# Row-pooling sort: both groups handled in one instruction per compare, two edge copies per merge, and a high/low block layout for the keys

A Trainium2 kernel in raw Bass, reviewed for correctness before it was run.

## The reference

~~~python
import numpy as np
import jax
import jax.numpy as jnp
def _softmax(x, axis=-1):
    return jax.nn.softmax(x, axis=axis)
def _gelu(x):
    return jax.nn.gelu(x, approximate=True)
def _silu(x):
    return jax.nn.silu(x)
def _sigmoid(x):
    return jax.nn.sigmoid(x)
def _layernorm(x, axis=-1, eps=1e-5):
    m = jnp.mean(x, axis=axis, keepdims=True)
    v = jnp.var(x, axis=axis, keepdims=True)
    return (x - m) / jnp.sqrt(v + eps)
def _scatter_add(tgt, idx, src, axis=0):
    return tgt.at[idx].add(src)
def _segment_sum(src, seg, n):
    return jax.ops.segment_sum(src, seg, n)
kernel_name = 'mk_metaformer_d1_conv_nhwc256_391ef7'
def setup_inputs(seed: int = 0):
    np.random.seed(seed)
    _w = jnp.asarray
    def _rec_inputs():
        import jax
        import jax.numpy as jnp
        _gk = jax.random.key(seed)
        x = -6.817e-05 + 0.9999 * jax.random.normal(jax.random.fold_in(_gk, 1), (4, 64, 64, 256), jnp.float32)
        return x
    x = _rec_inputs()
    def _L0_conv_setup():
        import jax, jax.numpy as jnp
        import numpy as np
        NB_POOLS = 256
        key = jax.random.key(seed)
        x = jax.random.normal(key, (4, 64, 64, 256), dtype=jnp.float32)
        return {'x': x}
    _L0_conv_all = _L0_conv_setup()
    _L0_conv_in = {k: v for k, v in _L0_conv_all.items() if k in ()}
    del _L0_conv_all
    def _L0_ffn_setup():
        import jax, jax.numpy as jnp
        import numpy as np
        B, N, D = (16, 4096, 256)
        NUM_EXPERTS, TOP_K, HEADS = (4, 2, 4)
        N_EDGES = 1048576
        LN_EPS = 1e-05
        def _layernorm(x, g, b):
            mu = x.mean(-1, keepdims=True)
            var = ((x - mu) ** 2).mean(-1, keepdims=True)
            return (x - mu) * jax.lax.rsqrt(var + LN_EPS) * g + b
        def _forward(x, edge_index, W_gat, att_src, att_dst, b_gat, ln_gamma, ln_beta, W1, b1, W2, b2):
            Bc, Nc, Dc = x.shape
            M = Bc * Nc
            x_flat = x.reshape(M, Dc)
            h = (x_flat @ W_gat).reshape(M, HEADS, NUM_EXPERTS)
            loops = jnp.arange(M, dtype=edge_index.dtype)
            src = jnp.concatenate([edge_index[0], loops])
            dst = jnp.concatenate([edge_index[1], loops])
            a_src = (h * att_src).sum(-1)
            a_dst = (h * att_dst).sum(-1)
            e = jax.nn.leaky_relu(a_src[src] + a_dst[dst], negative_slope=0.2)
            e_max = jax.ops.segment_max(e, dst, num_segments=M)
            ee = jnp.exp(e - e_max[dst])
            denom = jax.ops.segment_sum(ee, dst, num_segments=M)
            alpha = ee / (denom[dst] + 1e-16)
            msg = h[src] * alpha[:, :, None]
            agg = jax.ops.segment_sum(msg, dst, num_segments=M).reshape(M, HEADS * NUM_EXPERTS) + b_gat
            scores = _layernorm(agg, ln_gamma, ln_beta).reshape(M, HEADS, NUM_EXPERTS).mean(1)
            scores = scores.reshape(Bc, Nc, NUM_EXPERTS)
            topk_s, topk_i = jax.lax.top_k(scores, TOP_K)
            w = jax.nn.softmax(topk_s, axis=-1)
            out = jnp.zeros_like(x)
            for ei in range(NUM_EXPERTS):
                g = jnp.where(topk_i == ei, w, 0.0).sum(-1)
                hh = jax.nn.gelu(x @ W1[ei] + b1[ei], approximate=False)
                out = out + g[..., None] * (hh @ W2[ei] + b2[ei])
            return out
        key = jax.random.key(seed)
        ks = jax.random.split(key, 8)
        s = 0.05
        return {'x': jax.random.normal(ks[0], (B, N, D), jnp.float32), 'W_gat': jax.random.normal(ks[1], (D, HEADS * NUM_EXPERTS), jnp.float32) * s, 'att_src': jax.random.normal(ks[2], (HEADS, NUM_EXPERTS), jnp.float32) * s, 'att_dst': jax.random.normal(ks[3], (HEADS, NUM_EXPERTS), jnp.float32) * s, 'b_gat': jnp.zeros((HEADS * NUM_EXPERTS,), jnp.float32), 'ln_gamma': jnp.ones((HEADS * NUM_EXPERTS,), jnp.float32), 'ln_beta': jnp.zeros((HEADS * NUM_EXPERTS,), jnp.float32), 'W1': jax.random.normal(ks[4], (NUM_EXPERTS, D, 2 * D), jnp.float32) * s, 'b1': jnp.zeros((NUM_EXPERTS, 2 * D), jnp.float32), 'W2': jax.random.normal(ks[5], (NUM_EXPERTS, 2 * D, D), jnp.float32) * s, 'b2': jnp.zeros((NUM_EXPERTS, D), jnp.float32), 'edge_index': jax.random.randint(ks[6], (2, N_EDGES), 0, B * N, jnp.int32)}
    _L0_ffn_all = _L0_ffn_setup()
    _L0_ffn_in = {k: v for k, v in _L0_ffn_all.items() if k in ('W_gat', 'att_src', 'att_dst', 'b_gat', 'ln_gamma', 'ln_beta', 'W1', 'b1', 'W2', 'b2', 'edge_index', )}
    del _L0_ffn_all
    return {
        "x": x,
        "L0_ffn_W_gat": _L0_ffn_in["W_gat"],
        "L0_ffn_att_src": _L0_ffn_in["att_src"],
        "L0_ffn_att_dst": _L0_ffn_in["att_dst"],
        "L0_ffn_b_gat": _L0_ffn_in["b_gat"],
        "L0_ffn_ln_gamma": _L0_ffn_in["ln_gamma"],
        "L0_ffn_ln_beta": _L0_ffn_in["ln_beta"],
        "L0_ffn_W1": _L0_ffn_in["W1"],
        "L0_ffn_b1": _L0_ffn_in["b1"],
        "L0_ffn_W2": _L0_ffn_in["W2"],
        "L0_ffn_b2": _L0_ffn_in["b2"],
        "L0_ffn_edge_index": _L0_ffn_in["edge_index"],
    }
def reference(x, L0_ffn_W_gat, L0_ffn_att_src, L0_ffn_att_dst, L0_ffn_b_gat, L0_ffn_ln_gamma, L0_ffn_ln_beta, L0_ffn_W1, L0_ffn_b1, L0_ffn_W2, L0_ffn_b2, L0_ffn_edge_index):
    import jax
    import jax.numpy as jnp
    def _L0_conv_ref(x):
        import jax, jax.numpy as jnp
        import numpy as np
        NB_POOLS = 256
        B, H, W, F = x.shape
        M = H * W
        x3 = x.reshape(B, M, F)
        corr = jnp.einsum('bmf,bnf->bmn', x3, x3) / F
        s = -jnp.sort(-corr, axis=-1)
        ranks = jnp.round(jnp.linspace(1.0, M - 1, NB_POOLS)).astype(jnp.int32)
        pooled = jnp.take(s, ranks, axis=-1)
        return pooled.reshape(B, H, W, NB_POOLS)
    def _L0_ffn_ref(x, W_gat, att_src, att_dst, b_gat, ln_gamma, ln_beta, W1, b1, W2, b2, edge_index):
        import jax, jax.numpy as jnp
        import numpy as np
        B, N, D = (16, 4096, 256)
        NUM_EXPERTS, TOP_K, HEADS = (4, 2, 4)
        N_EDGES = 1048576
        LN_EPS = 1e-05
        def _layernorm(x, g, b):
            mu = x.mean(-1, keepdims=True)
            var = ((x - mu) ** 2).mean(-1, keepdims=True)
            return (x - mu) * jax.lax.rsqrt(var + LN_EPS) * g + b
        def _forward(x, edge_index, W_gat, att_src, att_dst, b_gat, ln_gamma, ln_beta, W1, b1, W2, b2):
            Bc, Nc, Dc = x.shape
            M = Bc * Nc
            x_flat = x.reshape(M, Dc)
            h = (x_flat @ W_gat).reshape(M, HEADS, NUM_EXPERTS)
            loops = jnp.arange(M, dtype=edge_index.dtype)
            src = jnp.concatenate([edge_index[0], loops])
            dst = jnp.concatenate([edge_index[1], loops])
            a_src = (h * att_src).sum(-1)
            a_dst = (h * att_dst).sum(-1)
            e = jax.nn.leaky_relu(a_src[src] + a_dst[dst], negative_slope=0.2)
            e_max = jax.ops.segment_max(e, dst, num_segments=M)
            ee = jnp.exp(e - e_max[dst])
            denom = jax.ops.segment_sum(ee, dst, num_segments=M)
            alpha = ee / (denom[dst] + 1e-16)
            msg = h[src] * alpha[:, :, None]
            agg = jax.ops.segment_sum(msg, dst, num_segments=M).reshape(M, HEADS * NUM_EXPERTS) + b_gat
            scores = _layernorm(agg, ln_gamma, ln_beta).reshape(M, HEADS, NUM_EXPERTS).mean(1)
            scores = scores.reshape(Bc, Nc, NUM_EXPERTS)
            topk_s, topk_i = jax.lax.top_k(scores, TOP_K)
            w = jax.nn.softmax(topk_s, axis=-1)
            out = jnp.zeros_like(x)
            for ei in range(NUM_EXPERTS):
                g = jnp.where(topk_i == ei, w, 0.0).sum(-1)
                hh = jax.nn.gelu(x @ W1[ei] + b1[ei], approximate=False)
                out = out + g[..., None] * (hh @ W2[ei] + b2[ei])
            return out
        return _forward(x, edge_index, W_gat, att_src, att_dst, b_gat, ln_gamma, ln_beta, W1, b1, W2, b2)
    def _gn(v, G=32, eps=1e-5):
        B_, H_, W_, C_ = v.shape
        g = v.reshape(B_, H_, W_, G, C_ // G)
        m = jnp.mean(g, axis=(1, 2, 4), keepdims=True)
        s = jnp.var(g, axis=(1, 2, 4), keepdims=True)
        return ((g - m) / jnp.sqrt(s + eps)).reshape(v.shape)
    def _ln_c(v, eps=1e-6):
        m = jnp.mean(v, axis=-1, keepdims=True)
        s = jnp.var(v, axis=-1, keepdims=True)
        return (v - m) / jnp.sqrt(s + eps)
    def _ln_t(v, eps=1e-5):
        m = jnp.mean(v, axis=-1, keepdims=True)
        s = jnp.var(v, axis=-1, keepdims=True)
        return (v - m) / jnp.sqrt(s + eps)
    def _to_tokens(v):
        B_, H_, W_, C_ = v.shape
        return v.reshape(B_, H_ * W_, C_)
    def _from_tokens(t, like):
        return t.reshape(like.shape)
    x = x + _L0_conv_ref(_ln_c(x))
    t = _to_tokens(x)
    t = t + _L0_ffn_ref(_ln_t(t), L0_ffn_W_gat, L0_ffn_att_src, L0_ffn_att_dst, L0_ffn_b_gat, L0_ffn_ln_gamma, L0_ffn_ln_beta, L0_ffn_W1, L0_ffn_b1, L0_ffn_W2, L0_ffn_b2, L0_ffn_edge_index)
    x = _from_tokens(t, x)
    return x
_drawn_inputs = setup_inputs
def setup_inputs(seed=0):
    import zlib
    import numpy as np
    out = dict(_drawn_inputs(seed))
    spreads = {'L0_ffn_b_gat': (0.0, 0.1),
     'L0_ffn_ln_gamma': (1.0, 0.2),
     'L0_ffn_ln_beta': (0.0, 0.1),
     'L0_ffn_b1': (0.0, 0.1),
     'L0_ffn_b2': (0.0, 0.1)}
    factors = {}
    for name, (base, spread) in spreads.items():
        noise = np.random.default_rng([zlib.crc32(name.encode()), seed]).standard_normal(out[name].shape)
        drawn = base * np.exp(spread * noise) if base else spread * noise
        out[name] = jnp.asarray(drawn.astype(out[name].dtype))
    for name, factor in factors.items():
        out[name] = (out[name] * factor).astype(out[name].dtype)
    return out
~~~

## The kernel before

This version passed the check below.

Parts that the change does not touch are left out, as marked.

~~~python
import numpy as np
import concourse.bass as bass
from concourse import mybir
F32 = mybir.dt.float32
BF16 = mybir.dt.bfloat16
I32 = mybir.dt.int32
ALU = mybir.AluOpType
ACT = mybir.ActivationFunctionType
AX = mybir.AxisListType
P = 128
IMAGES, SIDE, D = 4, 64, 256
M = SIDE * SIDE
TOKENS = IMAGES * M
TILES = TOKENS // P
PAIRS = TILES // 2
PAIRS_OF_IMAGE = M // P // 2
DC = D // P
BANK = 512
CORR_CHUNKS = M // BANK
EXPERTS, HEADS, HID = 4, 4, 512
HC = HID // P
GAT = HEADS * EXPERTS
TAB = HEADS + GAT + HEADS
LN_C_EPS, LN_T_EPS, LN_G_EPS = 1e-6, 1e-5, 1e-5
EDGES = 1048576
ECOLS = EDGES // P
ECHUNK = 512
EQ = 4
CHUNK = EQ * P
MAX_CHUNKS = EDGES // CHUNK + TILES
CHUNK_COLS = (MAX_CHUNKS + 8 + P - 1) // P
CAPACITY = CHUNK_COLS * P * CHUNK
SENTINEL = 255
BIG = float(2 ** 21)
MASKED = -1.0e30
SUPER = P
GROUPS = SUPER // 4
SCAT = 128
SCAT_SEMS = 8
SUM_SLOTS = 4
RING_GROUPS, LAG = 4, 2
HI_AT = 7 * M + M // 2
LOW_AT = HI_AT + (ECOLS + SUPER) // 2
C_IDENT, C_RANK, C_ONES, C_IOTA = 0, P, 2 * P, 3 * P
C_DIAG = 5 * P
C_FOLD = C_DIAG + 64
C_CID = C_FOLD + 16
C_WINDOW = C_CID + CHUNK_COLS
C_BEFORE = C_WINDOW + 2 * P - 1
C_PICK = C_BEFORE + 3 * GROUPS
C_LIFT = C_PICK + GROUPS
C_MEET = C_LIFT + 1
C_ALL = C_MEET + 1
C_NET = C_ALL
WIRES = P
HALF = WIRES // 2
UNIT_GROUPS = 4
SLOTS = 2
# ... lines 59 to 112 left out
def plan_matrices(plan, before, inside):
    out = []
    for how, layer, block in plan:
# ... lines 116 to 124 left out
        else:
            f, g = inside if how == "full" else inside[::-1]
            values = (0, 1) if block is not no_block else (0,)
            m = [matrix(before, [x for r in range(2) for x in in_rows(before, (f, g), (r, c))],
                        [x for r in values for x in in_rows(layer, (block, g), (r, c))],
                        layer == halving(2 * WIRES, WIRES)) for c in range(2)]
            inside = (block, g)
        assert all((x == m[0]).all() for x in m)
        if how == "tile":
            out.append(np.concatenate([m[0], m[0]]))
        elif how == "swapped":
            out.append(np.concatenate([np.concatenate([m[0][r:r + HALF]] * 2) for r in (0, HALF)], 1))
        else:
# ... lines 138 to 140 left out
LAYERS = [[(side + a, side + z) for side in (0, WIRES) for a, z in layer] for layer in layers()]
UP_TO_32 = len(LAYERS) - 7
SORT_PLAN = ([("corr", LAYERS[0], by_64)] + [("tile", x, by_64) for x in LAYERS[1:UP_TO_32]]
             + [("swapped", LAYERS[UP_TO_32], by_bit0)] + [("tile", x, by_bit0) for x in LAYERS[UP_TO_32 + 1:-2]])
LAST_PLAN = [("tile", LAYERS[-2], by_bit0), ("swapped", LAYERS[-1], no_block)]
MERGE_PLAN = ([("full", LAYERS[-2], by_bit3), ("tile", LAYERS[-1], by_bit3),
# ... lines 147 to 150 left out
LAST_NET = plan_matrices(LAST_PLAN, SORTED_16, INSIDE)[0]
MERGE_NET = plan_matrices(MERGE_PLAN, SORTED_16, INSIDE)[0]
WIRES_NET = matrix(LAYERS[-1], in_rows(LAYERS[-1], (no_block, by_side), (0, 0)), [(1, w, w) for w in range(WIRES)],
                   False)
NETS = SORT_NET + [WIRES_NET] + LAST_NET + MERGE_NET
NET_AT = [sum(m.shape[1] for m in NETS[:n]) for n in range(len(NETS) + 1)]
NET_COLS = NET_AT[-1]
def ticks_of_round(plan, first):
    wires = len(SORT_PLAN)
    at = [NET_AT[n] for n in list(range(wires)) + list(range(first, first + len(plan)))]
    out = [(how, a, layer == halving(2 * WIRES, WIRES)) for (how, layer, _), a in zip(SORT_PLAN + plan, at)]
    return out + [("wires", NET_AT[wires], False)]
MERGED_ROUNDS = 1
LO = MERGED_ROUNDS * SLOTS * UNIT_GROUPS * WIRES
ROUNDS = M // WIRES // UNIT_GROUPS // SLOTS
FRONT = [ticks_of_round(MERGE_PLAN, len(SORT_PLAN) + 1 + len(LAST_PLAN)) if j < MERGED_ROUNDS else
         ticks_of_round(LAST_PLAN, len(SORT_PLAN) + 1) for j in range(ROUNDS)]
TICK_OF = [(j, t) for j in range(ROUNDS) for t in range(len(FRONT[j]))]
PER_PAIR = len(TICK_OF)
LAST_FIRST = PER_PAIR - len(FRONT[-1]) + 1
C_TOTAL = C_NET + NET_COLS
# ... lines 172 to 190 left out
def sort_stages():
    out, p = [], WIRES
    while p < M:
        k = p
        while k >= 1:
            out.append((p, k))
            k //= 2
        p *= 2
    return out
STAGES = sort_stages()
N_STAGES = len(STAGES)
SPARSE = 4
N_FULL = N_STAGES - SPARSE
N_CARRIED = sum(k < p for p, k in STAGES[:N_FULL])
FIRST_MERGE = sum(p == WIRES for p, _ in STAGES)
def compared(buf, p, k):
    v = buf.rearrange("p (n b) -> p n b", b=2 * p)
    if k == p:
        return v[:, :, 0:p], v[:, :, p:2 * p]
    m = v[:, :, k:2 * p - k].rearrange("p n (g two i) -> p n g two i", two=2, i=k)
    return m[:, :, :, 0, :], m[:, :, :, 1, :]
def carried_over(buf, p, k):
    m = 2 * p // k
    return buf.rearrange("p (n m k) -> p n m k", m=m, k=k)[:, :, 0::m - 1, :]
def kept_before(s):
    return sum(k < p for p, k in STAGES[:min(s, N_FULL)])
RANKS = [int(r) for r in np.round(np.linspace(1.0, M - 1, D))]
STEP = 16
def runs_of(positions):
    at = set(positions)
    out = []
    for q in sorted(at):
        if q - STEP not in at:
            n = 1
            while q + STEP * n in at:
                n += 1
            out.append((q % STEP, q // STEP, q // STEP + n - 1))
    return out
def together(runs, k, other):
    steps = {b[0] - a[0] for a, b in zip(runs, runs[1:])} or {0}
    if len(steps) > 1 or min(steps) < 0 or len({(r + other) // STEP for r, _, _ in runs}) > 1:
        return None
    best = None
    for apart in range(0, 80) if len(runs) > 1 else [0]:
        first = min(lo - n * apart for n, (_, lo, _) in enumerate(runs))
        length = max(hi - n * apart for n, (_, _, hi) in enumerate(runs)) - first + 1
        inside = all(k <= (first + n * apart + m) * STEP + r < M - k
                     for n, (r, _, _) in enumerate(runs) for m in (0, length - 1))
        if inside and (best is None or length < best[5]):
            best = (runs[0][0], min(steps), first, apart, len(runs), length)
    return best
WORTH = 48
def operations(positions, k, other):
    left, out = sorted(runs_of(positions), key=lambda run: run[1:]), []
    while left:
        best = ([left[0]], together(left[:1], k, other), 0)
        for step in range(1, STEP):
            for taken in range(2, len(left) + 1):
                runs = [left[0]]
                for run in left[1:]:
                    if len(runs) < taken and run[0] == runs[-1][0] + step:
                        runs.append(run)
                way = together(runs, k, other) if len(runs) == taken else None
                if way:
                    extra = way[4] * way[5] - sum(hi - lo + 1 for _, lo, hi in runs)
                    gain = WORTH * (len(runs) - 1) - extra
                    if gain > best[2]:
                        best = (runs, way, gain)
# ... lines 259 to 270 left out
LARGER, SMALLER, KEPT = sparse_stages()
SPARSE_OPS = {k: (operations(LARGER[k], k, k), operations(SMALLER[k], k, -k)) for k in (8, 4, 2)}
RANK_OPS = [[together([run], 1, 0) for run in runs_of(kind[1])] for kind in (LARGER, SMALLER)]
TOP = 1 << (SPARSE - 1)
assert all(RANKS.index(q) == q // STEP for q in RANKS) and KEPT[1] == {M - 1} and KEPT[2] <= KEPT[TOP]
BROUGHT = {8: sorted(KEPT[8]), 4: sorted(KEPT[4] - KEPT[2]), 2: []}
class Tally:
# ... lines 278 to 289 left out
def build(nc, x, w_gat, att_src, att_dst, b_gat, ln_gamma, ln_beta, w1, b1, w2, b2, edges, consts, out):
    sb = nc.alloc_sbuf_tensor
    sem = nc.alloc_semaphore
    def scratch(name, shape, dt=F32):
        return nc.dram_tensor(name, shape, dt, kind="Internal").ap()
# ... lines 295 to 326 left out
    psum = nc.alloc_psum_tensor("psum", [P, 8, BANK], F32)
# ... lines 328 to 366 left out
def prepare(nc, b):
# ... lines 368 to 410 left out
    N_E = ECOLS // ECHUNK // 2
    SUBS = ECHUNK // 64
    N_X = TILES // 8
    with nc.Block() as block:
# ... lines 415 to 451 left out
        def _(dve):
# ... lines 453 to 472 left out
            STEPS = 5
            with dve.Fori(0, N_E) as i:
                for s in range(2):
# ... lines 476 to 492 left out
                    for u in range(SUBS):
                        h = u % 2
                        dve.wait_ge(hot_used, k * SUBS + max(u - 1, 0))
                        cols = slice(u * 64, u * 64 + 64)
                        nc.vector.tensor_tensor(hot16[h], hi4[:, cols].unsqueeze(2).broadcast_to([P, 64, 16]),
# ... lines 498 to 506 left out
            X_STEPS = 7
# ... lines 508 to 576 left out
def rank(nc, b):
    sem, carve, psum = b.sem, b.carve, b.psum
    RING = 4 * RING_GROUPS
    PAIR_OF_HOTS = 2 * SUPER * P
# ... lines 581 to 623 left out
    SUPERS = ECOLS // SUPER
# ... lines 625 to 630 left out
    with nc.Block() as block:
        @block.vector
        def _(dve):
# ... lines 634 to 646 left out
            t.then(nc.vector.tensor_tensor(starts, ends, chunks, ALU.subtract))
            nc.vector.tensor_scalar(carry[:, 0, :], starts, float(CHUNK), None, ALU.mult).then_inc(base_ready, 1)
            t.then(nc.vector.tensor_scalar(loops_f[:, 1:2], ends[:, P - 1:P], float(SUM_SLOTS - 1), float(SUM_SLOTS),
                                           ALU.add, ALU.max))
# ... lines 651 to 657 left out
            t.then(nc.vector.tensor_reduce(tile_f, before, AX.X, ALU.add))
            nc.vector.tensor_scalar(tile_i, tile_f, float(TILES - 1), None, ALU.min).then_inc(small_made, 1)
            def one_hot(slot, n, super_):
                for j in range(4 * n, 4 * n + 4):
# ... lines 662 to 681 left out
            with dve.Fori(0, SUPERS // 2) as i:
                for s in range(2):
# ... lines 684 to 692 left out
                    for g in range(GROUPS):
# ... lines 694 to 697 left out
                        nc.vector.tensor_reduce(places[:, bass.ds(k * SUPER + g * 4, 4)],
                                                psum[:, g % 4, :].rearrange("p (q c) -> p q c", c=P), AX.X,
                                                ALU.max).then_inc(rank_used, 1)
                        if g == 1:
                            add_gone(k)
# ... lines 703 to 714 left out
        def _(pe):
# ... lines 716 to 718 left out
            pe.wait_ge(base_ready, 1)
            def count(slot, g, bank):
                for j in range(4 * g, 4 * g + 4):
                    last = nc.tensor.matmul(psum[:, bank, 0:P], window[:, P - 1 - j:2 * P - 1 - j], hot[slot][:, j, :],
# ... lines 723 to 742 left out
            def ranks(k, s, first):
                bases(k, s)
                pe.wait_ge(digit_step, (k + 1) * 5)
                for g in range(GROUPS):
                    hs = hot[s][:, 4 * g:4 * g + 4, :]
                    out = psum[:, g % 4, :]
                    if not first or g >= 4:
                        pe.wait_ge(rank_used, k * GROUPS + (g - 3) if g >= 3 else k * GROUPS - (3 - g))
                    nc.tensor.matmul(out, pick[:, g:g + 1].broadcast_to([3 * GROUPS, P]),
# ... lines 752 to 782 left out
        def _(act):
            def steps_of(super_, s):
                if not isinstance(super_, int):
                    act.wait_ge(step_ready, super_ * GROUPS)
                nc.scalar.activation(low_s[s], low_all[:, bass.ds(super_ * SUPER, SUPER)], ACT.Copy).then_inc(
                    low_copied, 1)
                act.wait_ge(low_copied, super_ + 1)
                for g in range(GROUPS):
                    n = super_ * GROUPS + g
                    if not (isinstance(n, int) and n < RING_GROUPS):
                        act.wait_ge(gone_used, n - (RING_GROUPS - 1))
                    for j in range(4 * g, 4 * g + 4):
# ... lines 795 to 798 left out
            with act.Fori(0, SUPERS // 2) as i:
                for s in range(2):
                    k = i * 2 + s
                    act.wait_ge(count_ready, k + 1)
                    act.wait_ge(carry_sum_ready, k)
                    nc.scalar.activation(count_bf, psum[:, 4, 0:P], ACT.Copy).then_inc(count_copied, 1)
                    act.wait_ge(carry_sum_ready, k + 1)
                    nc.scalar.activation(carry[0:1, 1 - s, :], psum[0:1, 7, 0:P], ACT.Copy).then_inc(carry_ready, 1)
                    steps_of(k + 1, 1 - s)
        @block.sync
        def _(sp):
            sp.wait_ge(small_made, 1)
            with nc.allow_non_contiguous_dma("a few words"):
                sp.dma_start(b.chunk_tile_d.rearrange("q p -> p q"), tile_i).then_inc(small_out, 16)
            sp.dma_start(b.loops_d[:, :], loops_i[0:1, :]).then_inc(small_out, 16)
            for n in range(4):
                sp.wait_ge(place_made, n + 1)
                sp.dma_start(b.place_d[:, n * quarter:(n + 1) * quarter], place_i[:, n % 2, :]).then_inc(
                    place_out[n % 2], 16)
            sp.wait_ge(small_out, 32)
            for s in range(2):
                sp.wait_ge(place_out[s], 32)
def pool_rows(nc, b):
    sem, carve, psum, sb = b.sem, b.carve, b.psum, b.sb
    half = [[b.arena[:, (2 * n + g) * M:(2 * n + g + 1) * M] for g in range(2)] for n in range(2)]
    fresh = [b.arena[:, (4 + g) * M:(5 + g) * M] for g in range(2)]
    fresh_v = b.arena[:, 4 * M:6 * M].rearrange("p (g m) -> p g m", g=2)
    both = [b.arena[:, 2 * n * M:2 * (n + 1) * M].rearrange("p (g m) -> p g m", g=2) for n in range(2)]
    rows = sb("rows", [P, DC, 2 * P], F32)
    z = [sb(f"z{s}", [P, UNIT_GROUPS, 2 * P], F32) for s in range(SLOTS)]
    pooled = sb("pooled", [P, 2, D], F32)
    x2 = sb("x2", [P, 2, D], F32)
    tn = pooled
    tt = sb("tt", [P, DC, 2 * P], F32)
    tab = sb("tab", [P, 2, TAB], F32)
    hid = sb("hid", [P, HC, 2 * P], F32)
    ys = sb("ys", [P, 2, D], F32)
    stat = sb("stat", [P, 2, 6], F32)
    mv = sb("mv", [P, 2, 2], F32)
    std = sb("std", [P, 2], F32)
    var = sb("var", [P, 2], F32)
    rs = sb("rs", [P, 2], F32)
    rt = sb("rt", [P, 2], F32)
    word_s = sb("word_s", [P, 2, SCAT], I32)
    place_s = sb("place_s", [P, 2, SCAT], I32)
    hk_in, rows_in, weight_in = sem("hk_in"), sem("rows_in"), sem("ffn_weight_in")
    fe_ready = [sem(f"fe_ready{s}") for s in range(SLOTS)]
    fe_copied = [sem(f"fe_copied{s}") for s in range(SLOTS)]
    sorted_ = [sem(f"sorted{g}") for g in range(2)]
    carried = [sem(f"carried{g}") for g in range(2)]
    tailed = sem("tailed")
    resid_in, x2_ready, x2_out = sem("resid_in"), sem("x2_ready"), sem("x2_out")
    std_ready, tn_ready, tn_turned, tt_ready = sem("std2_ready"), sem("tn_ready"), sem("tn_turned"), sem("tt_ready")
    tab_ready, tab_copied, tab_out = sem("tab_ready"), sem("tab_copied"), sem("tab_out")
    hid_ready, gelu_ready, y_ready, y_copied = sem("hid_ready"), sem("gelu_ready"), sem("y_ready"), sem("y_copied")
    y_out = sem("y_out")
    dve_step = sem("dve_step_pool")
    pool_in = [sem(f"pool_in{s}") for s in range(2)]
    scattered = [sem(f"scattered{s}") for s in range(SCAT_SEMS)]
    x_p = b.x_t.rearrange("(i g) p d -> i p g d", g=2)
    x2_p = b.x2_d.rearrange("(i g) p d -> i p g d", g=2)
    y_p = b.y_d.rearrange("(i g) p (e d) -> i p e g d", g=2, e=EXPERTS)
# ... lines 861 to 863 left out
    TURNS = 3
    ALONE_TO = 2 + (PAIRS - 3) % TURNS
    assert (PAIRS - 1) % TURNS == 0
    ADD_AT, DEV_AT, NORM_AT = 4, 7, 8
    TURN_TICK, TAB_TICK, EXPERT_TICK, EXPERT_TICKS = 24, 27, 31, 20
    GELU_AFTER, DOWN_AFTER, OUT_AFTER = 3, 6, 9
    STEPS = 8
    FRONT_STEPS = N_STAGES - 2
    FRESH_READ = FIRST_MERGE + 1 if LO > 0 else 1
    def ticks_of(step):
        at = [min(PER_PAIR * n // FRONT_STEPS, PER_PAIR) for n in (step, step + 1)]
        return list(range(*at))
    with nc.Block() as block:
        @block.sync
        def _(sp):
            def load_rows(i):
                sp.dma_start(rows[:], b.xnt_d[:, :, bass.ds(i * (2 * P), 2 * P)]).then_inc(rows_in, 16)
            def first_stages_done(i):
                for s in range(SLOTS):
                    sp.wait_ge(fe_ready[s], i * PER_PAIR + LAST_FIRST)
            def stores(i):
                sp.wait_ge(x2_ready, i + 1)
# ... lines 886 to 904 left out
            for image in range(1, IMAGES + 1):
                first = PAIRS_OF_IMAGE * (image - 1) - 3 + (image > 1)
                with sp.Fori(max(first, 0), PAIRS_OF_IMAGE * image - 3) as i:
                    stores(i)
                    first_stages_done(i + 2)
# ... lines 910 to 923 left out
        def _(pe):
            def front(i, tick, s):
                j, t = TICK_OF[tick]
                how, at, _ = FRONT[j][t]
                if tick == 0 and s == 0:
                    pe.wait_ge(hk_in, (i // PAIRS_OF_IMAGE + 1) * 16)
                    pe.wait_ge(rows_in, (i + 1) * 16)
                if not (isinstance(i, int) and i == 0 and tick == 0):
                    pe.wait_ge(fe_copied[s], i * PER_PAIR + tick)
                    if how in ("tile", "swapped"):
                        pe.sem_inc(b.settled[3], 1)
# ... lines 935 to 992 left out
            def down(i, e, n):
# ... lines 994 to 1001 left out
                if first:
                    last = nc.tensor.matmul(psum[:, 6 + g, 0:D], b.ident[0:EXPERTS, e:e + 1].broadcast_to([EXPERTS, P]),
                                            b.b2s[:, :], start=False, stop=True)
                    last.then_inc(y_ready, 1)
            def ffn_piece(i, tick, half):
                if half == 0 and tick == TURN_TICK:
                    turned(i)
                if half == 0 and tick == TAB_TICK:
                    table(i)
                for e in range(EXPERTS):
                    at = tick - EXPERT_TICK - e * EXPERT_TICKS
                    if 0 <= at < HC // 2:
                        up(i, e, 2 * at + half)
                    if DOWN_AFTER <= at < DOWN_AFTER + 2:
                        down(i, e, 2 * (at - DOWN_AFTER) + half)
            def period(i, has_next, has_last):
                for tick in range(PER_PAIR):
                    for half in range(SLOTS):
                        if has_next:
                            front(i + 1, tick, half)
                        if has_last:
                            ffn_piece(i - 1, tick, half)
            for tick in range(PER_PAIR):
                for s in range(SLOTS):
                    front(0, tick, s)
            period(0, True, False)
            pe.wait_ge(weight_in, 32 * EXPERTS)
# ... lines 1029 to 1042 left out
        def _(dve):
# ... lines 1044 to 1065 left out
            def covered(view, op, shift, by_residue):
                residue, step, first, apart, runs, length = op
                at = first * STEP + residue + shift
                if by_residue:
                    at, across, along = at % STEP * D + at // STEP, step * D + apart, 1
                else:
                    across, along = step + apart * STEP, STEP
                if runs == 1:
                    return view[:, :, at:at + along * (length - 1) + 1:along]
                across = max(across, 1)
                v = view[:, :, at:at + (runs - 1) * across + along * (length - 1) + 1]
                return bass.AP(v.tensor, v.offset, [v.ap[0], v.ap[1], [across, runs], [along, length]])
            def place(q):
                return q % STEP * D + q // STEP
            def sparse(i, s, k, after_first):
                source, target = both[(s - 1) % 2], both[s % 2]
                if s == N_FULL:
                    for g in range(2):
                        dve.wait_ge(sorted_[g], (i + 1) * N_FULL)
                        dve.wait_ge(carried[g], i * N_CARRIED + kept_before(s))
                else:
                    dve.wait_ge(tailed, i * SPARSE + (s - N_FULL))
                if k == 1 and after_first:
                    dve.wait_ge(tn_turned, i)
                for ops, other, op in zip(RANK_OPS if k == 1 else SPARSE_OPS[k], (k, -k), (ALU.max, ALU.min)):
                    for runs in ops:
                        to = pooled[:, :, runs[2]:runs[2] + runs[5]] if k == 1 else covered(target, runs, 0, True)
                        last = nc.vector.tensor_tensor(to, covered(source, runs, 0, k < TOP),
                                                       covered(source, runs, other, k < TOP), op)
                for q in [M - 1] if k == 1 else BROUGHT[k]:
                    at, to = place(q) if k < TOP else q, place(q)
                    last = nc.vector.tensor_copy(pooled[:, :, D - 1:D] if k == 1 else target[:, :, to:to + 1],
                                                 source[:, :, at:at + 1])
                last.then_inc(tailed, 1)
            def sources(s, g):
                last = half[(s - 1) % 2][g]
                if s < FIRST_MERGE:
                    return [(fresh[g] if s == 0 else last, LO, M)]
                if s == FIRST_MERGE and LO > 0:
                    return [(fresh[g], 0, LO), (last, LO, M)]
                return [(last, 0, M)]
            def sort(i, after_first):
                for s, (p, k) in enumerate(STAGES):
                    if s >= N_FULL:
                        sparse(i, s, k, after_first)
                        continue
                    for g in range(2):
                        if s == 0 and g == 0:
                            for n in range(SLOTS):
                                dve.wait_ge(fe_copied[n], (i + 1) * PER_PAIR)
                        if s == 0 and after_first:
                            dve.wait_ge(tailed, i * SPARSE)
                        if s > 0 or after_first:
                            dve.wait_ge(sorted_[g], i * N_FULL + s)
                            dve.wait_ge(carried[g], i * N_CARRIED + kept_before(s))
                        for source, from_, to in sources(s, g):
                            hi_in, lo_in = compared(source[:, from_:to], p, k)
                            hi_out, lo_out = compared(half[s % 2][g][:, from_:to], p, k)
                            nc.vector.tensor_tensor(hi_out, hi_in, lo_in, ALU.max)
                            last = nc.vector.tensor_tensor(lo_out, hi_in, lo_in, ALU.min)
                        last.then_inc(sorted_[g], 1)
                    if after_first and s == ADD_AT:
                        residual(i - 1)
                    if after_first and s == NORM_AT:
                        normalise(i - 1)
            sort(0, False)
            with dve.Fori(0, (PAIRS - 1) // TURNS) as n:
                for r in range(TURNS):
                    sort(n * TURNS + (1 + r), True)
            residual(PAIRS - 1)
            normalise(PAIRS - 1)
        @block.scalar
        def _(act):
            def front(i, tick):
                j, t = TICK_OF[tick]
                how, _, meet = FRONT[j][t]
                for s in range(SLOTS):
                    act.wait_ge(fe_ready[s], i * PER_PAIR + (tick + 1))
                    bank = psum[:, 2 * s:2 * s + 2, :]
                    flat = z[s][:].rearrange("p n q -> p (n q)").rearrange("p (n q) -> p n q", n=2)
                    if how == "corr" and j < MERGED_ROUNDS:
                        for n in range(2):
                            last = nc.scalar.activation(flat[:, n, :], bank[:, n, :], ACT.Abs,
                                                        bias=b.cst[:, C_LIFT:C_LIFT + 1],
                                                        scale=(1.0 - 2.0 * n) / D)
                    elif how == "corr":
                        last = nc.scalar.activation(flat, bank, ACT.Abs, bias=b.cst[:, C_LIFT:C_LIFT + 1],
                                                    scale=1.0 / D)
                    elif how == "wires":
                        if tick + 1 == len(FRONT[0]) and s == 0 and not (isinstance(i, int) and i == 0):
                            for g in range(2):
                                act.wait_ge(sorted_[g], (i - 1) * N_FULL + FRESH_READ)
                        at = (j * SLOTS + s) * UNIT_GROUPS * WIRES
                        last = nc.scalar.activation(fresh_v[:, :, at:at + UNIT_GROUPS * WIRES], bank, ACT.Copy,
                                                    bias=-1.0)
                    elif meet:
                        last = nc.scalar.activation(flat, bank, ACT.Abs, bias=b.cst[:, C_MEET:C_MEET + 1])
                    else:
                        last = nc.scalar.activation(flat, bank, ACT.Abs)
                    last.then_inc(fe_copied[s], 1)
            def deviation(i):
                act.wait_ge(dve_step, i * STEPS + 3)
                nc.scalar.activation(std[:], var[:], ACT.Sqrt).then_inc(std_ready, 1)
            def turn(i):
                act.wait_ge(tn_turned, i + 1)
                if not (isinstance(i, int) and i == 0):
                    act.wait_ge(y_ready, i * EXPERTS * 2)
                nc.scalar.activation(tt[:].rearrange("p c t -> p (c t)"), psum[:, 4, :], ACT.Copy).then_inc(tt_ready, 1)
            def table(i):
                act.wait_ge(tab_ready, i + 1)
                act.wait_ge(tab_out, i * 16)
                nc.scalar.activation(tab[:].rearrange("p g f -> p (g f)"), psum[:, 5, 0:2 * TAB], ACT.Copy).then_inc(
                    tab_copied, 1)
            def hidden(i, e):
                act.wait_ge(hid_ready, (i * EXPERTS + (e + 1)) * HC)
                if e > 0 or not (isinstance(i, int) and i == 0):
                    act.wait_ge(y_ready, (i * EXPERTS + e) * 2)
                for m in range(HC):
                    nc.scalar.activation(hid[:, m, :], psum[:, 4 + m // 2, m % 2 * 2 * P:(m % 2 + 1) * 2 * P],
                                         ACT.Gelu, bias=b.b1s[:, e, m:m + 1]).then_inc(gelu_ready, 1)
            def expert_out(i, e):
                act.wait_ge(y_ready, (i * EXPERTS + (e + 1)) * 2)
                if e > 0 or not (isinstance(i, int) and i == 0):
                    act.wait_ge(y_out, (i * EXPERTS + e) * 16)
                nc.scalar.activation(ys[:], psum[:, 6:8, 0:D], ACT.Copy).then_inc(y_copied, 1)
            def carry(i, s, g):
                p, k = STAGES[s]
                act.wait_ge(sorted_[g], i * N_FULL + s)
                act.wait_ge(carried[g], i * N_CARRIED + kept_before(s))
                first = LO if s < FIRST_MERGE else 0
                nc.scalar.activation(carried_over(half[s % 2][g][:, first:M], p, k),
                                     carried_over(half[(s - 1) % 2][g][:, first:M], p, k), ACT.Copy).then_inc(carried[g], 1)
            def ffn_piece(i, tick):
                if tick == TURN_TICK + 1:
                    turn(i)
                if tick == TAB_TICK + 1:
                    table(i)
                for e in range(EXPERTS):
                    at = tick - EXPERT_TICK - e * EXPERT_TICKS
                    if at == GELU_AFTER:
                        hidden(i, e)
                    if at == OUT_AFTER:
                        expert_out(i, e)
            def period(i, has_next, has_last):
                for s, (p, k) in enumerate(STAGES):
                    ticks = ticks_of(s)
                    for g in range(2):
                        if k < p and s < N_FULL:
                            carry(i, s, g)
                        middle = len(ticks) // 2
                        for tick in (ticks[middle:] if g else ticks[:middle]):
                            if has_next:
                                front(i + 1, tick)
                            if has_last:
                                ffn_piece(i - 1, tick)
                    if has_last and s == DEV_AT:
                        deviation(i - 1)
            for tick in range(PER_PAIR):
                front(0, tick)
            period(0, True, False)
            for i in range(1, ALONE_TO):
                period(i, True, True)
            with act.Fori(0, (PAIRS - 1 - ALONE_TO) // TURNS) as n:
                for r in range(TURNS):
                    period(n * TURNS + (ALONE_TO + r), True, True)
            period(PAIRS - 1, False, True)
            deviation(PAIRS - 1)
# ... lines 1233 to 1238 left out
        def _(pool):
            per_sem = SCAT // SCAT_SEMS
            for s in range(SLOTS):
                pool.wait_ge(fe_copied[s], PER_PAIR)
            with pool.Fori(0, ECOLS // SCAT // 2) as i:
                for s in range(2):
# ... lines 1245 to 1252 left out
                    for j in range(SCAT):
                        pool.indirect_dma_start(
                            out=b.sorted_d[:, :], out_offset=bass.IndirectOffsetOnAxis(ap=place_s[:, s, j:j + 1], axis=0),
                            in_=word_s[:, s, j:j + 1], in_offset=None, bounds_check=CAPACITY - 1,
                            oob_is_err=False).then_inc(scattered[j % SCAT_SEMS], 16)
# ... lines 1258 to 1265 left out
def segment_max(nc, b):
    sem, carve, psum = b.sem, b.carve, b.psum
    N = SUM_SLOTS
    R = range(N)
    MOST = (MAX_CHUNKS + N) // N
# ... lines 1271 to 1276 left out
    word = [carve(at + 16 * s, [EQ], I32) for s in R]
    source = [carve(at + 16 * s + 4, [EQ], I32) for s in R]
    low = [carve(at + 16 * s + 8, [EQ], I32) for s in R]
    best = [carve(at + 16 * s + 12, [HEADS]) for s in R]
    at += 16 * N
# ... lines 1282 to 1302 left out
    with nc.Block() as block:
# ... lines 1304 to 1327 left out
        def _(dve):
            def take_apart(i, s):
                dve.wait_ge(word_in[s], (i + 1) * 16)
                nc.vector.tensor_scalar(source[s], word[s], 8, None, ALU.logical_shift_right)
                nc.vector.tensor_scalar(low[s], word[s], 255, None, ALU.bitwise_and).then_inc(source_ready, 1)
                dve.wait_ge(source_ready, i * N + (s + 1))
                nc.vector.tensor_tensor(other[s], b.iota.unsqueeze(1).broadcast_to([P, EQ, P]),
# ... lines 1335 to 1342 left out
            t.then(nc.vector.tensor_tensor(counted, none.unsqueeze(2).broadcast_to([P, TILES, HEADS]),
                                           b.last_row[:, 0:HEADS].unsqueeze(1).broadcast_to([P, TILES, HEADS]),
                                           ALU.add))
            nc.vector.tensor_tensor(top, counted, table[:, :, 0:HEADS], ALU.max).then_inc(counted_ready, 1)
            dve.wait_ge(counted_ready, 1)
            with dve.Fori(0, rounds) as i:
                for s in R:
                    dve.wait_ge(turned[s], i + 1)
                    tile = dve.value_load(tiles_i[0:1, bass.ds(i * N + s, 1)], min_val=0, max_val=TILES - 1)
                    nc.vector.tensor_reduce(best[s], psum[:, 4 * (s % 2):4 * (s % 2) + 4, :], AX.X,
                                            ALU.max).then_inc(best_ready[s % 2], 1)
                    dve.wait_ge(spread_ready[s], i + 1)
                    dve.wait_ge(got_in[s], (i + 1) * (16 * EQ))
# ... lines 1356 to 1358 left out
                    tops = top[:, bass.ds(tile, 1), :].rearrange("p o h -> p (o h)")
                    nc.vector.tensor_tensor(tops, tops, best[s], ALU.max).then_inc(topped, 1)
        @block.scalar
        def _(act):
# ... lines 1363 to 1403 left out
def segment_sum(nc, b):
    sem, carve, psum = b.sem, b.carve, b.psum
    W = HEADS + GAT
# ... lines 1407 to 1417 left out
    R = range(SUM_SLOTS)
# ... lines 1419 to 1440 left out
    N = SUM_SLOTS
    MOST = (MAX_CHUNKS + N) // N
# ... lines 1443 to 1446 left out
    with nc.Block() as block:
# ... lines 1448 to 1464 left out
        def _(dve):
# ... lines 1466 to 1487 left out
            with dve.Fori(0, rounds) as i:
                first = i * N
                for s in R:
                    dve.wait_ge(chunk_in[s], (i + 1) * 32)
                    nc.vector.tensor_scalar(low[s], word[s], 255, None, ALU.bitwise_and).then_inc(low_ready, 1)
                for s in R:
                    dve.wait_ge(low_ready, first + (s + 1))
# ... lines 1495 to 1548 left out
        def _(act):
# ... lines 1550 to 1553 left out
            with act.Fori(0, rounds) as i:
                first = i * N
                for s in R:
                    act.wait_ge(turned, first + (s + 1))
                    act.wait_ge(looked_up, first)
                    nc.scalar.activation(hot_t[s].rearrange("p q e -> p (q e)"), psum[:, s, :], ACT.Copy).then_inc(
                        copied, 1)
                for s in R:
# ... lines 1562 to 1564 left out
def route(nc, b):
    sem, carve, psum = b.sem, b.carve, b.psum
    W = HEADS + GAT
# ... lines 1568 to 1650 left out
def combine(nc, b):
    sem, carve = b.sem, b.carve
    Q, SLOTS = 2, 3
# ... lines 1654 to 1661 left out
    ROUNDS = TILES // Q
    LOOPS = ROUNDS // SLOTS
# ... lines 1664 to 1709 left out
_ORDER = ["x", "L0_ffn_W_gat", "L0_ffn_att_src", "L0_ffn_att_dst", "L0_ffn_b_gat", "L0_ffn_ln_gamma",
          "L0_ffn_ln_beta", "L0_ffn_W1", "L0_ffn_b1", "L0_ffn_W2", "L0_ffn_b2", "L0_ffn_edge_index"]
def program(nc, inputs):
    arrays, args = {}, []
    for name in _ORDER:
        a = np.ascontiguousarray(inputs[name])
        arrays[f"in_{name}"] = a
        args.append(nc.dram_tensor(f"in_{name}", a.shape, mybir.dt.from_np(a.dtype), kind="ExternalInput").ap())
    c = shape_constants()
    arrays["in_constants"] = c
    args.append(nc.dram_tensor("in_constants", c.shape, F32, kind="ExternalInput").ap())
    args.append(nc.dram_tensor("out_0", (IMAGES, SIDE, SIDE, D), F32, kind="ExternalOutput").ap())
# ... lines 1722 to 1731 left out
~~~

## The change

The pooling sort used to run every full compare stage once per group, and the Scalar engine copied the untouched edges at every full stage with k < p. This version lays both groups side by side, with the not-yet-merged 3072 columns of each group first and the already merged 1024 columns last, so one max and one min cover both groups. A merge now needs only two edge copies, because an edge element that no stage touches stays valid in the buffer where the first stage of the merge left it. At the merge of 1024-runs, `bring_together` reads the blocks from the split layout and writes the plain group-major layout that later stages expect.

~~~diff
--- before.py
+++ after.py
@@ -200,21 +200,25 @@
 STAGES = sort_stages()
 N_STAGES = len(STAGES)
 SPARSE = 4
 N_FULL = N_STAGES - SPARSE
-N_CARRIED = sum(k < p for p, k in STAGES[:N_FULL])
+MERGES = sorted({p for p, _ in STAGES})
+N_CARRIED = 2 * len(MERGES)
 FIRST_MERGE = sum(p == WIRES for p, _ in STAGES)
 def compared(buf, p, k):
     v = buf.rearrange("p (n b) -> p n b", b=2 * p)
     if k == p:
         return v[:, :, 0:p], v[:, :, p:2 * p]
     m = v[:, :, k:2 * p - k].rearrange("p n (g two i) -> p n g two i", two=2, i=k)
     return m[:, :, :, 0, :], m[:, :, :, 1, :]
-def carried_over(buf, p, k):
-    m = 2 * p // k
-    return buf.rearrange("p (n m k) -> p n m k", m=m, k=k)[:, :, 0::m - 1, :]
-def kept_before(s):
-    return sum(k < p for p, k in STAGES[:min(s, N_FULL)])
+def first_of(p):
+    return STAGES.index((p, p))
+def edges_of(buf, p, which):
+    w, at, apart = ((p // 4, 1, 5), (p // 8, 0, 15))[which]
+    return buf.rearrange("p (n m w) -> p n m w", m=2 * p // w, w=w)[:, :, at::apart, :]
+def carried_before(s):
+    p, k = STAGES[s]
+    return 2 * MERGES.index(p) + (k <= p // 4) + (k <= p // 16)
 RANKS = [int(r) for r in np.round(np.linspace(1.0, M - 1, D))]
 STEP = 16
 def runs_of(positions):
     at = set(positions)
@@ -819,11 +823,12 @@
             for s in range(2):
                 sp.wait_ge(place_out[s], 32)
 def pool_rows(nc, b):
     sem, carve, psum, sb = b.sem, b.carve, b.psum, b.sb
-    half = [[b.arena[:, (2 * n + g) * M:(2 * n + g + 1) * M] for g in range(2)] for n in range(2)]
-    fresh = [b.arena[:, (4 + g) * M:(5 + g) * M] for g in range(2)]
-    fresh_v = b.arena[:, 4 * M:6 * M].rearrange("p (g m) -> p g m", g=2)
+    keys = [b.arena[:, 2 * n * M:2 * (n + 1) * M] for n in range(2)]
+    fresh = b.arena[:, 4 * M:6 * M]
+    fresh_low = fresh[:, 2 * (M - LO):].rearrange("p (g m) -> p g m", g=2)
+    fresh_high = fresh[:, 0:2 * (M - LO)].rearrange("p (g m) -> p g m", g=2)
     both = [b.arena[:, 2 * n * M:2 * (n + 1) * M].rearrange("p (g m) -> p g m", g=2) for n in range(2)]
     rows = sb("rows", [P, DC, 2 * P], F32)
     z = [sb(f"z{s}", [P, UNIT_GROUPS, 2 * P], F32) for s in range(SLOTS)]
     pooled = sb("pooled", [P, 2, D], F32)
@@ -843,10 +848,9 @@
     place_s = sb("place_s", [P, 2, SCAT], I32)
     hk_in, rows_in, weight_in = sem("hk_in"), sem("rows_in"), sem("ffn_weight_in")
     fe_ready = [sem(f"fe_ready{s}") for s in range(SLOTS)]
     fe_copied = [sem(f"fe_copied{s}") for s in range(SLOTS)]
-    sorted_ = [sem(f"sorted{g}") for g in range(2)]
-    carried = [sem(f"carried{g}") for g in range(2)]
+    sorted_, carried = sem("sorted"), sem("carried")
     tailed = sem("tailed")
     resid_in, x2_ready, x2_out = sem("resid_in"), sem("x2_ready"), sem("x2_out")
     std_ready, tn_ready, tn_turned, tt_ready = sem("std2_ready"), sem("tn_ready"), sem("tn_turned"), sem("tt_ready")
     tab_ready, tab_copied, tab_out = sem("tab_ready"), sem("tab_copied"), sem("tab_out")
@@ -1079,11 +1083,10 @@
                 return q % STEP * D + q // STEP
             def sparse(i, s, k, after_first):
                 source, target = both[(s - 1) % 2], both[s % 2]
                 if s == N_FULL:
-                    for g in range(2):
-                        dve.wait_ge(sorted_[g], (i + 1) * N_FULL)
-                        dve.wait_ge(carried[g], i * N_CARRIED + kept_before(s))
+                    dve.wait_ge(sorted_, (i + 1) * N_FULL)
+                    dve.wait_ge(carried, (i + 1) * N_CARRIED)
                 else:
                     dve.wait_ge(tailed, i * SPARSE + (s - N_FULL))
                 if k == 1 and after_first:
                     dve.wait_ge(tn_turned, i)
@@ -1096,35 +1099,52 @@
                     at, to = place(q) if k < TOP else q, place(q)
                     last = nc.vector.tensor_copy(pooled[:, :, D - 1:D] if k == 1 else target[:, :, to:to + 1],
                                                  source[:, :, at:at + 1])
                 last.then_inc(tailed, 1)
-            def sources(s, g):
-                last = half[(s - 1) % 2][g]
-                if s < FIRST_MERGE:
-                    return [(fresh[g] if s == 0 else last, LO, M)]
-                if s == FIRST_MERGE and LO > 0:
-                    return [(fresh[g], 0, LO), (last, LO, M)]
-                return [(last, 0, M)]
+            def compare(source, target, p, k):
+                hi_in, lo_in = compared(source, p, k)
+                hi_out, lo_out = compared(target, p, k)
+                nc.vector.tensor_tensor(hi_out, hi_in, lo_in, ALU.max)
+                return nc.vector.tensor_tensor(lo_out, hi_in, lo_in, ALU.min)
+            def block_of(buf, n):
+                n_high = (M - LO) // 1024
+                at, each = (n * 1024, M - LO) if n < n_high else (2 * (M - LO) + (n - n_high) * 1024, LO)
+                return bass.AP(buf.tensor, buf.offset + at, [buf.ap[0], [each, 2], [1, 1024]])
+            def bring_together(source, target):
+                for n in range(0, M // 1024, 2):
+                    hi_in, lo_in = block_of(source, n), block_of(source, n + 1)
+                    out = target.rearrange("p (g m) -> p g m", g=2)[:, :, n * 1024:(n + 2) * 1024]
+                    nc.vector.tensor_tensor(out[:, :, 0:1024], hi_in, lo_in, ALU.max)
+                    last = nc.vector.tensor_tensor(out[:, :, 1024:2048], hi_in, lo_in, ALU.min)
+                return last
             def sort(i, after_first):
+                high = slice(0, 2 * (M - LO))
+                low = slice(2 * (M - LO), 2 * M)
                 for s, (p, k) in enumerate(STAGES):
                     if s >= N_FULL:
                         sparse(i, s, k, after_first)
                         continue
-                    for g in range(2):
-                        if s == 0 and g == 0:
-                            for n in range(SLOTS):
-                                dve.wait_ge(fe_copied[n], (i + 1) * PER_PAIR)
-                        if s == 0 and after_first:
+                    source, target = keys[(s - 1) % 2], keys[s % 2]
+                    if s == 0:
+                        for n in range(SLOTS):
+                            dve.wait_ge(fe_copied[n], (i + 1) * PER_PAIR)
+                        if after_first:
                             dve.wait_ge(tailed, i * SPARSE)
-                        if s > 0 or after_first:
-                            dve.wait_ge(sorted_[g], i * N_FULL + s)
-                            dve.wait_ge(carried[g], i * N_CARRIED + kept_before(s))
-                        for source, from_, to in sources(s, g):
-                            hi_in, lo_in = compared(source[:, from_:to], p, k)
-                            hi_out, lo_out = compared(half[s % 2][g][:, from_:to], p, k)
-                            nc.vector.tensor_tensor(hi_out, hi_in, lo_in, ALU.max)
-                            last = nc.vector.tensor_tensor(lo_out, hi_in, lo_in, ALU.min)
-                        last.then_inc(sorted_[g], 1)
+                        last = compare(fresh[:, high], target[:, high], p, k)
+                    else:
+                        dve.wait_ge(sorted_, i * N_FULL + s)
+                        if k in (p // 4, p // 16):
+                            dve.wait_ge(carried, i * N_CARRIED + carried_before(s))
+                        if s < FIRST_MERGE:
+                            last = compare(source[:, high], target[:, high], p, k)
+                        elif s == FIRST_MERGE:
+                            compare(source[:, high], target[:, high], p, k)
+                            last = compare(fresh[:, low], target[:, low], p, k)
+                        elif (p, k) == (1024, 1024):
+                            last = bring_together(source, target)
+                        else:
+                            last = compare(source, target, p, k)
+                    last.then_inc(sorted_, 1)
                     if after_first and s == ADD_AT:
                         residual(i - 1)
                     if after_first and s == NORM_AT:
                         normalise(i - 1)
@@ -1152,12 +1172,12 @@
                         last = nc.scalar.activation(flat, bank, ACT.Abs, bias=b.cst[:, C_LIFT:C_LIFT + 1],
                                                     scale=1.0 / D)
                     elif how == "wires":
                         if tick + 1 == len(FRONT[0]) and s == 0 and not (isinstance(i, int) and i == 0):
-                            for g in range(2):
-                                act.wait_ge(sorted_[g], (i - 1) * N_FULL + FRESH_READ)
+                            act.wait_ge(sorted_, (i - 1) * N_FULL + FRESH_READ)
                         at = (j * SLOTS + s) * UNIT_GROUPS * WIRES
-                        last = nc.scalar.activation(fresh_v[:, :, at:at + UNIT_GROUPS * WIRES], bank, ACT.Copy,
+                        to, at = (fresh_low, at) if at < LO else (fresh_high, at - LO)
+                        last = nc.scalar.activation(to[:, :, at:at + UNIT_GROUPS * WIRES], bank, ACT.Copy,
                                                     bias=-1.0)
                     elif meet:
                         last = nc.scalar.activation(flat, bank, ACT.Abs, bias=b.cst[:, C_MEET:C_MEET + 1])
                     else:
@@ -1187,15 +1207,14 @@
                 act.wait_ge(y_ready, (i * EXPERTS + (e + 1)) * 2)
                 if e > 0 or not (isinstance(i, int) and i == 0):
                     act.wait_ge(y_out, (i * EXPERTS + e) * 16)
                 nc.scalar.activation(ys[:], psum[:, 6:8, 0:D], ACT.Copy).then_inc(y_copied, 1)
-            def carry(i, s, g):
-                p, k = STAGES[s]
-                act.wait_ge(sorted_[g], i * N_FULL + s)
-                act.wait_ge(carried[g], i * N_CARRIED + kept_before(s))
-                first = LO if s < FIRST_MERGE else 0
-                nc.scalar.activation(carried_over(half[s % 2][g][:, first:M], p, k),
-                                     carried_over(half[(s - 1) % 2][g][:, first:M], p, k), ACT.Copy).then_inc(carried[g], 1)
+            def carry(i, p, which):
+                s = first_of(p)
+                act.wait_ge(sorted_, i * N_FULL + (s + 1))
+                to = 2 * (M - LO) if s < FIRST_MERGE else 2 * M
+                nc.scalar.activation(edges_of(keys[(s + 1) % 2][:, 0:to], p, which),
+                                     edges_of(keys[s % 2][:, 0:to], p, which), ACT.Copy).then_inc(carried, 1)
             def ffn_piece(i, tick):
                 if tick == TURN_TICK + 1:
                     turn(i)
                 if tick == TAB_TICK + 1:
@@ -1208,17 +1227,22 @@
                         expert_out(i, e)
             def period(i, has_next, has_last):
                 for s, (p, k) in enumerate(STAGES):
                     ticks = ticks_of(s)
-                    for g in range(2):
-                        if k < p and s < N_FULL:
-                            carry(i, s, g)
-                        middle = len(ticks) // 2
-                        for tick in (ticks[middle:] if g else ticks[:middle]):
-                            if has_next:
-                                front(i + 1, tick)
-                            if has_last:
-                                ffn_piece(i - 1, tick)
+                    middle = len(ticks) // 2
+                    for tick in ticks[:middle]:
+                        if has_next:
+                            front(i + 1, tick)
+                        if has_last:
+                            ffn_piece(i - 1, tick)
+                    for which in range(2):
+                        if k == p >> (which + 1):
+                            carry(i, p, which)
+                    for tick in ticks[middle:]:
+                        if has_next:
+                            front(i + 1, tick)
+                        if has_last:
+                            ffn_piece(i - 1, tick)
                     if has_last and s == DEV_AT:
                         deviation(i - 1)
             for tick in range(PER_PAIR):
                 front(0, tick)
~~~

## The check

The check is the build for the chip, then a run in the instruction-level simulator with its race detector on. The run must end, and the outputs must be finite and agree with the reference within bounds. The ways it can end:

A. it passes
B. a data race: two accesses to the same memory (SBUF, PSUM or DRAM) that nothing orders, a PSUM bank conflict among them
C. a semaphore race: a wait that different increments can meet, or an increment or clear that is not ordered with a wait and can change what the wait sees
D. deadlock or hang: instructions wait on each other for ever, whether the build finds the cycle, the simulator stops, or the run times out
E. NaN or inf turns up in an output or on the way
F. wrong values: finite, but they differ from the reference by more than the check allows
G. a read of memory that was never written or still holds another tile's data, or an access out of bounds
H. the build refuses the kernel: no space, an operand or instruction that the hardware rules do not allow, or a check of the builder such as low-precision accumulation
I. the chip stops the program with an error

## The review, before the run

**Edge copies, the riskiest claim.** Let s be stage (p, p), with its output in `keys[s%2]` = A and the other buffer B.
- Stage s+1 (k=p/2) writes B[p/2, 3p/2). Stage s+2 (k=p/4) reads B[p/4, 7p/4), so B needs [p/4, p/2) and [3p/2, 7p/4). `edges_of` with `(p // 4, 1, 5)` takes pieces 1 and 6 of 8, which are exactly those.
- Stage s+3 reads A from p/8. A[p/8, p/4) still holds stage s output, because s+2 writes only from p/4.
- Stage s+4 (k=p/16) reads B from p/16. The second copy, pieces 0 and 15 of 16, supplies [0, p/8) and [15p/8, 2p).
- From there the outer edges are in both buffers, so later stages and the sparse tail read valid data.

**Ordering of the copies.**
- Both copies wait for `i * N_FULL + (s + 1)`, so stage s has written A and finished reading B.
- Copy 0 reads A[p/4, p/2), which s+2 overwrites. Stage s+2 waits for `carried` at 2·index+1.
- Copy 1 reads A[0, p/8), first overwritten by s+4, which waits for 2·index+2.
- While copy 1 runs, s+1 to s+3 write only B[p/2..), A[p/4..) and B[p/8, 15p/8). All are disjoint from its ranges.
- A copy no longer reads an earlier copy's output, so dropping ACT's wait on `carried` loses no RAW order. Successive merges are chained through `carried`, then `sorted_`.

**Counts.** `MERGES` has five entries, so `N_CARRIED` is 10. ACT issues one copy at k=p/2 and one at k=p/4 of each merge, also 10. `sorted_` gains 46 per pair. The sparse entry waits for `(i + 1) * N_FULL` and `(i + 1) * N_CARRIED`, so nothing leaks into the next pair.

**Pair boundary.** Stage 0 drops the old `sorted_` and `carried` waits. It still waits for `tailed` at `i * SPARSE`, and the sparse entry already waited for both semaphores. The arena reuse is ordered.

**Fresh buffer.** Stage 0 reads the high part and stage 8 the low part. ACT's first rewrite waits for `(i - 1) * N_FULL + FRESH_READ`, which is 9 stages and covers both reads. Stage 0's `fe_copied` wait covers the writes.

**Layout.** The high part has 3072 columns per group, divisible by 256, 512 and 1024; the low part has 1024. No block crosses a group boundary before p=1024. Round 0 writes offsets 0 and 512 of `fresh_low`; later rounds subtract `LO`. The high part is 6144 columns, so copies at p=128 stay out of the unwritten low keys.

**`bring_together`.** Blocks 0 to 2 use `each` = 3072. Block 3 starts at 6144 with `each` = 1024. Pairs (0,1) and (2,3) go to [0, 2048) and [2048, 4096) of each group. The block order differs from before, but every run is sorted the same way, so the merge result does not change. Stage 27 reads `keys[0]` and writes `keys[1]`, so nothing overlaps in place.

**Shapes.** The compare views keep at most three free dimensions, as before. `bass.AP(...)` is built the way `covered` already builds it. The stepped slice rounds up, as the old `0::m - 1` needed.

**Deadlock.** DVE stage first+2 needs ACT's middle of step first+1, as group 1 did before; first+4 needs only step first+2. The fresh wait and `turn` need DVE stage 8, whose copies are issued at ACT steps 1 and 2, well before ticks 25 and later. The new dependencies are no tighter than those that passed.

**Numerics.** Only max, min and fp32 copies move, so the sorted values are unchanged.

**Least trusted place.** The copy window between stages s+2 and s+4 deserves the least trust, since DVE now waits at only two stages per merge. The ranges above close it. What remains is an unseen use of a removed name.

Chances: A 88%, B 4%, C 1%, D 2%, E 0.5%, F 2.5%, G 0.5%, H 1%, I 0.5%.

Forecast: A

## The result

The version passed the check. It also gave the right result on a Trainium2 chip.

## Why

The check passed, and the chip gave the right result, so the new copy schedule and the new layout hold together. No run with a part left out is shown, so the reasons below come from the code.

**Which buffer holds an edge element.** Take a merge whose first stage, index f, writes A, and call the other key buffer B. Stage f+1 fills the middle [p/2, 3p/2) of B. Stage f+2 reads B from p/4 to 7p/4. In `((p // 4, 1, 5), (p // 8, 0, 15))[which]`, the first entry copies pieces 1 and 6 of 8, which are the two missing ranges.

Stage f+3 reads A from p/8, and A[p/8, p/4) still holds the output of stage f. Stage f+4 reads B from p/16, and the second entry has copied [0, p/8) and [15p/8, 2p). After that both buffers hold valid edges, up to the sparse tail, which starts from `keys[1]`. Had the second copy been only p/16 wide, stage f+4 would have read old contents from B[p/16, p/8). Not run.

**Order between the Scalar and Vector engines.** Both copies wait with `act.wait_ge(sorted_, i * N_FULL + (s + 1))`, so stage f has written A and finished reading B. In the other direction, `if k in (p // 4, p // 16):` guards the Vector engine.

Stage f+2 overwrites the source of the first copy, and stage f+4 overwrites part of the source of the second. Stage f+1 touches ranges disjoint from both copies. Stage f+3 writes over the first copy's target in B, but it follows f+2, which waited for that copy; stages f+2 and f+3 stay clear of the second copy's ranges. Dropping `p // 16` from that test would leave nothing ordering stage f+4's write to A against the copy's read, nor its read of B against the copy's write. Not run.

**Counts.** There are 50 stages, of which 46 are full, and five merges. `N_CARRIED` is therefore 10. The condition `k == p >> (which + 1)` fires ten times a pair, and `carried_before` returns 1 to 10 at the ten guarded stages. The sparse entry waits for all 46 and all 10, and stage 0 of the next pair waits for `tailed`. That closes the pair boundary without the old waits.

**Layout.** Each group has 3072 high columns and 1024 low ones. Both divide by 1024, so blocks up to p=512 never straddle the two groups. At p=1024, `block_of` takes block 3 at column 6144 with a group distance of 1024. With the high part's distance of 3072, the second group would have started at 9216, past the 8192 columns of the buffer. Stage 27 reads `keys[0]` and writes `keys[1]`, so the rearrangement is not in place.

The runs now pair differently from before, but each is sorted. A merge sort built from max and min gives the same values whatever runs it pairs.

**The fresh buffer.** Its high part is read at stage 0 and its low part at stage 8. The wait for `FRESH_READ`, which is 9, comes before the first rewrite of either part.

**Progress.** The old stages f+2 onwards each needed, per group, the copy made in the Scalar step before, and the second group's copy was issued in the middle of that step. The new copies sit at that same middle point, there are fewer of them, and they wait for no later Vector stage than before. Counted in whole stages, no wait between the two engines is tighter than before.

**Not settled.** `PER_PAIR` depends on lines left out, so the exact tick spacing cannot be counted. How much time the change saves is not shown.

## On a chip

The Trainium skill's page on VectorE reports that without a semaphore an instruction can read stale data from the one just before it on that engine. In the code each full stage after stage 0 waits on `sorted_` for the stage before it, and the chip run shown gave the right result, though it says nothing of other inputs or timings.

## The review in hindsight

The forecast was right. The step that decided it was the interval trace of one merge: "From there the outer edges are in both buffers, so later stages and the sparse tail read valid data." It named each missing range, matched it to a copied piece, and then showed that stages s+1 to s+3 write none of the second copy's columns while it may be in flight.

One argument was thinner than it needed to be. The deadlock paragraph says the copies come "well before ticks 25 and later", but how many ticks fall into one step depends on `PER_PAIR`, which the printed lines do not fix. The firm support is the comparison with the earlier version. There, Vector stage 8 needed the copies of Scalar steps 1 to 7; now it needs only those of steps 1 and 2, so any schedule that made progress before has more room here.

## What to carry to other kernels

When a change removes copies between two alternating buffers, write down for every stage which interval it reads and which buffer last held each part of it validly; a copy may go only where that table stays complete. When it also removes waits, check that each stage left without one touches columns disjoint from any copy that may still be in flight, and that the next guarded stage is the first to overlap. When a layout splits a buffer into parts of different length, check that every block size divides each part and that each part uses its own distance between groups.
